# A change to a kernel

A Trainium2 kernel in raw Bass. Each change is traced through the code before it is run; then its result is given, and at the end why.

## The inputs

The reference program's inputs, by name, type and shape:

~~~text
x: float32 [4, 512, 512]
ctx_1024: float32 [4, 512, 256]
L0_attn_weight_qkv: float32 [768, 512]
L0_attn_weight_proj: float32 [512, 512]
L0_xattn_in_proj_w: float32 [512, 256]
L0_xattn_conv_w: float32 [512, 4]
L0_xattn_conv_b: float32 [512]
L0_xattn_x_proj_w: float32 [48, 512]
L0_xattn_dt_proj_w: float32 [512, 16]
L0_xattn_dt_proj_b: float32 [512]
L0_xattn_A_log: float32 [512, 16]
L0_xattn_D: float32 [512]
L0_ffn_lut: float32 [16]
L0_ffn_gate_idx: int32 [1376, 512]
L0_ffn_up_idx: int32 [1376, 512]
L0_ffn_down_idx: int32 [512, 1376]
~~~

## The kernel

This version passes the check below. Parts that the changes do not touch are left out, as marked.

~~~python
import concourse.bass as bass
from concourse import mybir
from contextlib import ExitStack
S, L, H = 4, 512, 512
QT, HD = 4, 32
DM, DI, DS, DR, TAPS = 256, 512, 16, 16, 4
P = 128
LQ = L // S
# ... lines 9 to 16 stand in the diff
EPS = 1e-5
MASKED = -1e30
def decoder_kernel(nc, xT, x, ctxT, wqkvT, wpT, ipT, chan, xpT, dtT, lut, idx, ident_c, headsum_c, spread_c,
                   pick_c, out):
    f32, bf16, i32 = mybir.dt.float32, mybir.dt.bfloat16, mybir.dt.int32
# ... lines 22 to 27 stand in the diff
    top = ExitStack()
    with top:
        def sem(name, ctx=top):
            return ctx.enter_context(nc.semaphore(name))
        ident = top.enter_context(nc.sbuf_tensor("ident", [P, P], f32))
        banks = top.enter_context(nc.psum_tensor("banks", [P, 8, 512], f32))
# ... lines 34 to 36 left out
        rstd = top.enter_context(nc.sbuf_tensor("rstd", [P, 4], f32))
# ... lines 38 to 48 stand in the diff
    ctx = ExitStack()
    with ctx:
        def sb(name, shape, dt=f32):
            return ctx.enter_context(nc.sbuf_tensor(name, shape, dt))
        def sem(name):
            return ctx.enter_context(nc.semaphore(name))
        NH = 4 * QT
        wqkv = sb("wqkv", [P, HT, 6 * P])
        wp = sb("wp", [P, QT, H])
# ... lines 58 to 69 stand in the diff
        score = sb("score", [P, S, S, NH])
        prob = sb("prob", [P, S, S, NH])
# ... lines 72 to 93 stand in the diff
        skip_d = lambda et: ch[:, et, TAPS + 2:TAPS + 3]
        a_log = ch[:, :, TAPS + 3:TAPS + 3 + DS]
# ... lines 96 to 152 stand in the diff
                def load_ctx(m):
# ... lines 154 to 157 left out
                def load_xT(c):
                    if c:
                        sp.wait_ge(q_out, S * c)
                        sp.wait_ge(kv_out, S * c)
                    for t in range(HT):
                        source = xT.rearrange("(t p) (s c l) -> t p s c l", p=P, s=S, c=S)[t, :, :, c, :]
                        sp.dma_start(xT_sb[:, t], source).then_inc(xT_in, 16)
                def load_x(c):
                    if c:
# ... lines 167 to 174 stand in the diff
                        sp.wait_ge(c_stored, 16 * (m + 1))
                    if g >= CR:
                        sp.wait_ge(hc_ready, ET * (g - CR) + ET)
                    sp.dma_start(crep[:, g % CR, :], c_scratch[m, n:n + 1, :].to_broadcast([P, L]))\
                        .then_inc(crep_in[g % CR], 16)
                def store_x1(c):
# ... lines 181 to 190 stand in the diff
                load_ctx(1)
                load_x(0)
# ... lines 193 to 219 stand in the diff
            def _(pe):
# ... lines 221 to 229 stand in the diff
                        pe.wait_ge(kv_ready, S * m + i + 1)
# ... lines 231 to 237 stand in the diff
                        pe.wait_ge(relu_ready, ET * m + i + 1)
                    elif kind == "duT":
                        pe.wait_ge(duT_ready, S * m + i + 1)
                    elif kind == "att":
                        pe.wait_ge(attT_ready, S * m + nth(i) + 1)
                    else:
                        pe.wait_ge(res_ready, S * m + nth(i) + 1)
                def in_proj(m, et, bank):
                    if et == 0:
                        pe.wait_ge(ctx_in, 16 * m + 16)
                    for t in range(DM // P):
                        last = mm(banks[:, bank, :], ip[:, t, et * P:(et + 1) * P], ctx_sb[:, t, :],
                                  start=t == 0, stop=t == DM // P - 1)
                    last.then_inc(inproj_out, 1)
                def project_kv(c, s, bank):
# ... lines 253 to 255 left out
                    for t in range(HT):
                        last = mm(banks[:, bank, 0:2 * P], xT_sb[:, t, s, :], wqkv[:, t, QT * P:6 * P],
                                  start=t == 0, stop=t == HT - 1)
                    last.then_inc(kv_out, 1)
                def project_q(c, s, bank):
                    for t in range(HT):
                        last = mm(banks[:, bank, :], xT_sb[:, t, s, :], wqkv[:, t, 0:QT * P],
                                  start=t == 0, stop=t == HT - 1)
                    last.then_inc(q_out, 1)
                def x_proj(m, bank):
# ... lines 266 to 283 stand in the diff
                    for et in range(ET):
# ... lines 285 to 295 stand in the diff
                    for t in range(QT):
                        last = mm(banks[:, bank, :], attT[:, s, t, :], wp[:, t, :], start=t == 0, stop=t == QT - 1)
                    last.then_inc(proj_out, 1)
                def do_job(job):
                    kind, m, i = job
                    wait_for_bank(job)
                    bank = bank_of(job)
# ... lines 303 to 316 left out
                    elif kind == "att":
                        attention_transposed(m, i, bank)
                    else:
                        project(m, i, bank)
                def input_transposed(k):
# ... lines 322 to 340 stand in the diff
                for k in range(UNITS):
# ... lines 342 to 358 stand in the diff
                A(negA[:], a_log, ACT.Exp).then_inc(negA_ready, 1)
                def keep_in(m, et):
# ... lines 361 to 363 left out
                    A(conv_in[:, et, TAPS - 1:], banks[:, bank_of(("in", m, et)), :], ACT.Copy).then_inc(xp_ready, 1)
                def keep_kv(c, s):
                    if s == 0 and c:
                        act.wait_ge(pv_step, N_PV * c)
                    act.wait_ge(kv_out, S * c + s + 1)
# ... lines 369 to 391 stand in the diff
                        .then_inc(bt_ready, 1)
                def absolute(m, et):
                    if et == 0 and m:
                        act.wait_ge(duT_out, S * m)
                    act.wait_ge(delta_out, ET * m + et + 1)
                    A(expneg[:, et, :], banks[:, bank_of(("dt", m, et)), :], ACT.Abs, bias=dt_b(et))\
                        .then_inc(abs_ready, 1)
# ... lines 399 to 404 left out
                def keep_duT(m, lc):
                    if lc == 0 and m:
                        act.wait_ge(scaled_ready, S * DS * m)
                    act.wait_ge(duT_out, S * m + lc + 1)
                    A(duT[:, lc, :], banks[:, bank_of(("duT", m, lc)), :], ACT.Copy).then_inc(duT_ready, 1)
                def exp_scores(c):
# ... lines 411 to 420 stand in the diff
                    if n == 0:
                        act.wait_ge(duT_ready, S * m + S)
                        act.wait_ge(bt_ready, m + 1)
                    if g >= 2:
                        act.wait_ge(dbu_out, ET * (g - 2) + ET)
# ... lines 426 to 448 left out
                for et in range(ET):
                    absolute(0, et)
                exp_negative(0)
                keep_q(0, 2)
                keep_q(0, 1)
# ... lines 454 to 534 stand in the diff
                                keep_attT(c, 3)
            @block.vector
            def _(dve):
                V = nc.vector
                def conv(m, i):
                    j, et = CONV[i]
# ... lines 541 to 547 stand in the diff
                    else:
                        dve.wait_ge(conv_tap, 16 * m + conv_count(j - 1, et))
                        V.scalar_tensor_tensor(conv_acc[:, et, :], tap, conv_w(et, j), conv_acc[:, et, :],
                                               ALU.mult, ALU.add).then_inc(conv_tap, 1)
# ... lines 552 to 566 left out
                def softplus(m, et):
                    dve.wait_ge(base_ready, m + 1)
                    dve.wait_ge(ln_ready, m + 1)
                    V.tensor_tensor(delta[:, m % 2, et, :], delta[:, m % 2, et, :], relu[:, et, :], ALU.add)\
# ... lines 571 to 577 stand in the diff
                    dve.wait_ge(prod_ready, S * c + nth(i) + 1)
                    V.tensor_reduce(score[:, i, 0:i + 1, :], buf[:, 0:i + 1, :].rearrange("p j (h d) -> p j h d", d=HD),
                                    AX.X, ALU.add).then_inc(score_ready, 1)
# ... lines 581 to 596 left out
                def residual(c, s):
                    dve.wait_ge(proj_out, S * c + nth(s) + 1)
                    if s == S - 1:
                        dve.wait_ge(x_in, 16 * c + 16)
                    V.tensor_tensor(x_sb[:, s, :], banks[:, bank_of(("proj", c, s)), :], x_sb[:, s, :], ALU.add)\
                        .then_inc(res_ready, 1)
                    dve.wait_ge(res_ready, S * c + nth(s) + 1)
                    V.bn_stats(stats[:, s, :], x_sb[:, s, :]).then_inc(stat_ready, 1)
                    dve.wait_ge(stat_ready, S * c + nth(s) + 1)
                    V.bn_aggr(meanvar[:, s, :], stats[:, s, :]).then_inc(mv_ready, 1)
# ... lines 607 to 609 left out
                def mean_shift(c):
                    dve.wait_ge(rstd_ready, c + 1)
                    V.scalar_tensor_tensor(shift[:], meanvar[:, :, 0], -1.0, rstd[:], ALU.mult, ALU.mult)\
                        .then_inc(shift_ready, 1)
                def normalized(c, s):
                    dve.wait_ge(shift_ready, c + 1)
# ... lines 616 to 631 stand in the diff
                V.tensor_scalar(negA[:], negA[:], -1.0, None, ALU.mult).then_inc(setup_done, 1)
# ... lines 633 to 650 left out
                for b in range(S):
                    more = b + 1 < S
                    m = c = b + 1
                    for n in range(DS):
                        for et in range(ET):
                            at = (n, et)
# ... lines 657 to 665 stand in the diff
                                elif at == (1, 1):
# ... lines 667 to 685 left out
                                elif at == (6, 2):
# ... lines 687 to 694 stand in the diff
                                    positive(m, 3)
                                elif at == (8, 0):
                                    one_plus(m)
                                elif at == (8, 1):
# ... lines 699 to 732 stand in the diff
                def head_products(c, i):
# ... lines 734 to 739 stand in the diff
                    shape = [P, i + 1, QT, P]
                    G.tensor_tensor(buf[:, 0:i + 1, :].rearrange("p j (t d) -> p j t d", d=P),
                                    q[:, i, :].rearrange("p (t d) -> p t d", d=P).unsqueeze(1).to_broadcast(shape),
# ... lines 743 to 778 stand in the diff
                        pool.wait_ge(x1_ready, S * c)
                    G.tensor_tensor(rstd[:], vareps[:], minus_half[:], ALU.pow).then_inc(rstd_ready, 1)
                G.memset(minus_half[:], -0.5).then_inc(half_ready, 1)
# ... lines 782 to 784 left out
                for b in range(S):
                    more = b + 1 < S
                    c = b + 1
# ... lines 788 to 810 stand in the diff
    stats, meanvar, vareps, rstd, shift, minus_half = ln
    ctx = ExitStack()
    with ctx:
        def sb(name, shape, dt=f32):
            return ctx.enter_context(nc.sbuf_tensor(name, shape, dt))
        def sem(name):
            return ctx.enter_context(nc.semaphore(name))
# ... lines 818 to 936 left out
                def residual(b):
                    pe.wait_ge(x1_in[b], 16)
                    for lt in range(4):
                        if b:
                            pe.wait_ge(x2_ready, (b - 1) * 4 + lt + 1)
                        mm(banks[:, 2 + lt, :], ident[:], x1b[b][:, lt, :], start=True, stop=False)
                        if lt == 0:
                            pe.wait_ge(gated, b + 1)
                        for et in range(4):
                            last = mm(banks[:, 2 + lt, et * P:(et + 1) * P], yb[b][:, et, lt * P:(lt + 1) * P],
                                      ident[:], start=False, stop=et == 3)
                        last.then_inc(sum_out, 1)
# ... lines 949 to 1278 left out
    xp = arr("L0_xattn_x_proj_w")
# ... lines 1280 to 1284 left out
    rows = np.arange(P)
# ... lines 1286 to 1319 left out
~~~

## The check

Each version is built for the chip and then run in the instruction-level simulator with its race detector on. The run must end, and the outputs must be finite and agree with the reference within bounds. A version can fail by a data race, a semaphore race, a deadlock, NaN or inf, wrong values, a read of memory that it has not written, or a refusal by the build. The simulator fills memory that was never written with NaN and refuses most reads of bytes that still belong to an earlier tile.

## Change 1, to the kernel above

~~~diff
--- before.py
+++ after.py
@@ -9,8 +9,9 @@
 ET = DI // P
 HT = H // P
 CR = 4
-DR_RING = 6
-ST_RING = 6
+DR_RING = 4
+GR = 4
+NB = 4
 F = 1376
 FT = -(-F // P)
 FLAST = F - (FT - 1) * P
@@ -22,6 +23,7 @@
     ALU, ACT, AX = mybir.AluOpType, mybir.ActivationFunctionType, mybir.AxisListType
     x1_scratch = nc.dram_tensor("x1_scratch", [S, L, H], f32, kind="Internal").ap()
     y_scratch = nc.dram_tensor("y_scratch", [S, DI, L], f32, kind="Internal").ap()
+    y2_scratch = nc.dram_tensor("y2_scratch", [S, DI, L], f32, kind="Internal").ap()
     c_scratch = nc.dram_tensor("c_scratch", [S, DS, L], f32, kind="Internal").ap()
     x2_scratch = nc.dram_tensor("x2_scratch", [S, L, H], f32, kind="Internal").ap()
     wd_scratch = nc.dram_tensor("wd_scratch", [FT, P, H], f32, kind="Internal").ap()
@@ -38,11 +40,12 @@
         shift = top.enter_context(nc.sbuf_tensor("shift", [P, 4], f32))
         minus_half = top.enter_context(nc.sbuf_tensor("minus_half", [P, 4], f32))
         stage1(nc, top, ident, banks, (stats, meanvar, vareps, rstd, shift, minus_half), xT, x, ctxT, wqkvT, wpT,
-               ipT, chan, xpT, dtT, ident_c, x1_scratch, y_scratch, c_scratch)
+               ipT, chan, xpT, dtT, ident_c, x1_scratch, y_scratch, y2_scratch,
+               c_scratch)
         stage234(nc, top, ident, banks, (stats, meanvar, vareps, rstd, shift, minus_half), lut, idx,
                  x1_scratch, y_scratch, x2_scratch, wd_scratch, out)
 def stage1(nc, top, ident, banks, ln, xT, x, ctxT, wqkvT, wpT, ipT, chan, xpT, dtT, ident_c, x1_scratch,
-           y_scratch, c_scratch):
+           y_scratch, y2_scratch, c_scratch):
     f32 = mybir.dt.float32
     ALU, ACT, AX = mybir.AluOpType, mybir.ActivationFunctionType, mybir.AxisListType
     stats, meanvar, vareps, rstd, shift, minus_half = ln
@@ -58,12 +61,13 @@
         ip = sb("ip", [P, DM // P, DI])
         ch = sb("ch", [P, ET, TAPS + 3 + DS])
         xp_w = sb("xp_w", [P, ET, 3 * DS])
-        dt_w = sb("dt_w", [DR, DI])
+        dt_w = sb("dt_w", [3 * DS, DI])
         negA = sb("negA", [P, ET, DS])
         ctx_sb = sb("ctx_sb", [P, DM // P, L])
         xT_sb = sb("xT_sb", [P, HT, S, LQ])
         x_sb = sb("x_sb", [P, S, H])
         q = sb("q", [P, S, H])
+        attT = q[:].rearrange("p s (t l) -> p s t l", l=LQ)
         kv = sb("kv", [P, S, 2 * P])
         prod_a = sb("prod_a", [P, 4, H])
         prod_b = sb("prod_b", [P, 3, H])
@@ -72,22 +76,22 @@
         rowmax = sb("rowmax", [P, S, NH])
         rowsum = sb("rowsum", [P, S, NH])
         rowinv = sb("rowinv", [P, S, NH])
-        attT = sb("attT", [P, S, QT, LQ])
         conv_in = sb("conv_in", [P, ET, TAPS - 1 + L])
         conv_acc = sb("conv_acc", [P, ET, L])
         expneg = sb("expneg", [P, ET, L])
-        u = sb("u", [P, 2, ET, L])
+        u = sb("u", [P, ET, L])
         delta = sb("delta", [P, 2, ET, L])
-        bc_rows = sb("bc_rows", [2 * DS, L])
-        dt_lo = sb("dt_lo", [DR, L])
+        bc_dt = sb("bc_dt", [3 * DS, L])
         BT = sb("BT", [P, 2, S, DS])
         duT = sb("duT", [P, S, DI])
         scaled = sb("scaled", [P, 2, S, DI])
         crep = sb("crep", [P, CR, L])
         decay = sb("decay", [P, DR_RING, L])
-        state = sb("state", [P, ST_RING, L])
+        state = sb("state", [P, GR, ET, L])
         relu = conv_in[:, :, TAPS - 1:]
         du = expneg
+        skip = conv_acc
+        b_rows, c_rows, dt_lo = bc_dt[0:DS, :], bc_dt[DS:2 * DS, :], bc_dt[2 * DS:3 * DS, :]
         conv_w = lambda et, j: ch[:, et, j:j + 1]
         conv_b = lambda et: ch[:, et, TAPS:TAPS + 1]
         dt_b = lambda et: ch[:, et, TAPS + 1:TAPS + 2]
@@ -96,57 +100,61 @@
         (ip_in, ch_in, wqkv_in, w_in, ctx_in, xT_in, x_in, negA_ready, setup_done, half_ready, inproj_out, xp_ready,
          conv_tap, u_ready, xproj_out, bc_ready, bt_out, bt_ready, delta_out, abs_ready, expneg_ready, relu_ready,
          onep_ready, ln_ready, corr_ready, base_ready, delta_ready, du_ready, duT_out, duT_ready, scaled_ready,
-         decay_ready, dbu_out, scan_ready, hc_ready, nsum_done, y_ready, kv_out, kv_ready, q_out, q_ready, prod_ready,
+         decay_ready, dbu_out, scan_ready, hc_ready, skip_ready, y_init, even_sum, odd_sum, kv_out, kv_ready, q_out, q_ready, prod_ready,
          score_ready, max_ready, sub_ready, exp_ready, sum_ready, inv_ready, prob_ready, pv_step, att_out, attT_ready,
          proj_out, res_ready, stat_ready, mv_ready, ve_ready, rstd_ready, shift_ready, x1_ready, c_stored, x1_out,
          y_out) = [sem(n) for n in (
              "ip_in ch_in wqkv_in w_in ctx_in xT_in x_in negA_ready setup_done half_ready inproj_out xp_ready "
              "conv_tap u_ready xproj_out bc_ready bt_out bt_ready delta_out abs_ready expneg_ready relu_ready "
              "onep_ready ln_ready corr_ready base_ready delta_ready du_ready duT_out duT_ready scaled_ready "
-             "decay_ready dbu_out scan_ready hc_ready nsum_done y_ready kv_out kv_ready q_out q_ready prod_ready "
+             "decay_ready dbu_out scan_ready hc_ready skip_ready y_init even_sum odd_sum kv_out kv_ready q_out q_ready prod_ready "
              "score_ready max_ready sub_ready exp_ready sum_ready inv_ready prob_ready pv_step att_out attT_ready "
              "proj_out res_ready stat_ready mv_ready ve_ready rstd_ready shift_ready x1_ready c_stored x1_out "
              "y_out").split()]
         crep_in = [sem(f"crep_in{r}") for r in range(CR)]
         UN = DS * ET
         UNITS = S * UN
-        LAG = 4
         N_W = 4
         DOWN = (3, 2, 1, 0)
         nth = lambda s: S - 1 - s
-        PV = ([(3, j) for j in range(4)] + [(3, "half"), (3, "sum")] + [(2, j) for j in range(3)]
-              + [(2, "half"), (2, "sum")] + [(1, 0), (1, 1), (1, "sum"), (0, 0)])
-        PV_DONE = {3: PV.index((3, "sum")) + 1, 2: PV.index((2, "sum")) + 1, 1: PV.index((1, "sum")) + 1,
-                   0: len(PV)}
+        PV = [(i, j) for i in DOWN for j in range(i + 1)]
         N_PV = len(PV)
+        pv_done = lambda i: sum(k + 1 for k in DOWN if k >= i)
         CONV = [(0, 0), (0, 1), (1, 0), (1, 1), (0, 2), (2, 0), (0, 3), (2, 1), (1, 2), (3, 0), (1, 3), (3, 1), (2, 2),
                 (2, 3), (3, 2), (3, 3)]
         conv_count = lambda j, et: CONV.index((j, et)) + 1
         RAMP_JOBS = ([("in", 0, et) for et in range(ET)] + [("kv", 0, s) for s in range(S)] + [("q", 0, 3)]
                      + [("xp", 0, 0), ("bt", 0, 0)] + [("dt", 0, et) for et in range(ET)]
                      + [("q", 0, 2), ("q", 0, 1), ("q", 0, 0)] + [("duT", 0, lc) for lc in range(S)])
-        EARLY_ATT = {(2, 0): 3, (2, 2): 2, (3, 0): 1, (3, 2): 0}
-        JOBS_AT = {(0, 1): ("in", 0), (0, 3): ("in", 1), (1, 1): ("in", 2), (1, 3): ("in", 3),
-                   (2, 1): ("kv", 0), (2, 3): ("kv", 1), (3, 1): ("kv", 2), (3, 3): ("kv", 3),
-                   (4, 1): ("q", 3), (5, 1): ("xp", 0), (5, 3): ("bt", 0),
+        EARLY_ATT = {(1, 0): 3, (1, 2): 2}
+        JOBS_AT = {(0, 2): ("in", 0), (0, 3): ("in", 1), (1, 1): ("in", 2), (1, 3): ("in", 3),
+                   (2, 0): ("att", 1), (2, 1): ("kv", 0), (2, 2): ("att", 0), (2, 3): ("kv", 1),
+                   (3, 1): ("kv", 2), (3, 3): ("kv", 3),
+                   (4, 0): ("proj", 3), (4, 2): ("proj", 2), (5, 0): ("proj", 1), (5, 1): ("xp", 0),
+                   (5, 2): ("proj", 0), (5, 3): ("bt", 0),
                    (6, 0): ("dt", 0), (6, 1): ("dt", 1), (6, 3): ("dt", 2), (7, 0): ("dt", 3),
-                   (7, 2): ("q", 2), (8, 1): ("q", 1), (9, 1): ("q", 0),
-                   (10, 1): ("proj", 3), (11, 1): ("proj", 2), (12, 1): ("proj", 1), (13, 1): ("proj", 0),
-                   (13, 3): ("duT", 0), (14, 0): ("duT", 1), (14, 1): ("duT", 2), (14, 2): ("duT", 3),
-                   (15, 0): ("att", 3), (15, 1): ("att", 2), (15, 2): ("att", 1), (15, 3): ("att", 0)}
+                   (7, 2): ("q", 3), (8, 1): ("q", 2), (9, 1): ("q", 1), (9, 3): ("q", 0),
+                   (12, 2): ("duT", 0), (13, 0): ("duT", 1), (13, 2): ("duT", 2), (14, 0): ("duT", 3),
+                   (15, 2): ("att", 3)}
+        LATE_ATT = {(0, 1): 2}
         def jobs_of(b, n, et):
             out = []
             if b == 0 and (n, et) in EARLY_ATT:
                 out.append(("att", 0, EARLY_ATT[n, et]))
             if (n, et) in JOBS_AT:
                 kind, i = JOBS_AT[n, et]
-                if kind == "proj":
+                if kind == "proj" or kind == "att" and i < 2:
                     out.append((kind, b, i))
                 elif b + 1 < S:
                     out.append((kind, b + 1, i))
+            if b and (n, et) in LATE_ATT:
+                out.append(("att", b, LATE_ATT[n, et]))
             return out
         ORDERED = RAMP_JOBS + [job for b in range(S) for n in range(DS) for et in range(ET) for job in jobs_of(b, n, et)]
-        bank_of = lambda job: 2 + ORDERED.index(job) % 2
+        bank_of = lambda job: NB + ORDERED.index(job) % (8 - NB)
+        def group_sum(g):
+            b, n = divmod(g, DS)
+            return (odd_sum if n % 2 else even_sum), 16 * (DS // 2 * b + n // 2 + 1)
         with nc.Block() as block:
             @block.sync
             def _(sp):
@@ -167,8 +175,8 @@
                         sp.wait_ge(x1_out, 16 * c)
                     sp.dma_start(x_sb[:], x.rearrange("s (c p) h -> p s c h", p=P)[:, :, c, :]).then_inc(x_in, 16)
                 def store_c(m):
-                    sp.wait_ge(bc_ready, 2 * m + 1)
-                    sp.dma_start(c_scratch[m], bc_rows[DS:2 * DS, :]).then_inc(c_stored, 16)
+                    sp.wait_ge(bc_ready, m + 1)
+                    sp.dma_start(c_scratch[m], c_rows).then_inc(c_stored, 16)
                 def repeat_c(g):
                     m, n = divmod(g, DS)
                     if n == 0:
@@ -181,10 +189,13 @@
                     sp.wait_ge(x1_ready, S * c + S)
                     sp.dma_start(x1_scratch.rearrange("s (c p) h -> p s c h", p=P)[:, :, c, :], x_sb[:])\
                         .then_inc(x1_out, 16)
-                def store_y(m):
-                    sp.wait_ge(y_ready, ET * m + ET)
-                    sp.dma_start(y_scratch.rearrange("b (t p) l -> p b t l", p=P)[:, m], u[:, m % 2])\
-                        .then_inc(y_out, 16)
+                def store_skip(m):
+                    sp.wait_ge(skip_ready, ET * m + ET)
+                    sp.dma_start(y_scratch.rearrange("b (t p) l -> p b t l", p=P)[:, m], skip[:]).then_inc(y_init, 16)
+                def store_first_odd(m):
+                    sp.wait_ge(hc_ready, UN * m + 2 * ET)
+                    sp.dma_start(y2_scratch.rearrange("b (t p) l -> p b t l", p=P)[:, m],
+                                 state[:, (DS * m + 1) % GR]).then_inc(odd_sum, 16)
                 sp.dma_start(ip[:], ipT.rearrange("(t p) n -> p t n", p=P)).then_inc(ip_in, 16)
                 load_ctx(0)
                 load_xT(0)
@@ -193,27 +204,28 @@
                 store_c(0)
                 for g in range(CR - 1):
                     repeat_c(g)
+                store_skip(0)
                 for b in range(S):
                     for n in range(DS):
                         g = DS * b + n + CR - 1
-                        if n == 0:
-                            if b == 0:
-                                load_xT(1)
-                            else:
-                                store_x1(b - 1)
-                        if n == 1 and b:
-                            load_x(b)
-                            store_y(b - 1)
+                        if n == 0 and b == 0:
+                            load_xT(1)
                         if n == 3 and b + 2 < S:
                             load_ctx(b + 2)
                         if n == 6 and b + 1 < S:
                             store_c(b + 1)
                         if n == 11 and b + 2 < S:
                             load_xT(b + 2)
+                        if n == 11 and b + 1 < S:
+                            store_skip(b + 1)
+                        if n == 13:
+                            store_x1(b)
+                        if n == 15 and b + 1 < S:
+                            load_x(b + 1)
                         if g < DS * S:
                             repeat_c(g)
-                store_x1(S - 1)
-                store_y(S - 1)
+                        if n == 2:
+                            store_first_odd(b)
                 sp.wait_ge(x1_out, 16 * S)
                 sp.wait_ge(y_out, 16 * S)
             @block.tensor
@@ -221,9 +233,9 @@
                 mm = nc.tensor.matmul
                 def wait_for_bank(job):
                     at = ORDERED.index(job)
-                    if at < 2:
+                    if at < 8 - NB:
                         return
-                    kind, m, i = ORDERED[at - 2]
+                    kind, m, i = ORDERED[at - 8 + NB]
                     if kind == "in":
                         pe.wait_ge(xp_ready, ET * m + i + 1)
                     elif kind == "kv":
@@ -231,7 +243,7 @@
                     elif kind == "q":
                         pe.wait_ge(q_ready, S * m + nth(i) + 1)
                     elif kind == "xp":
-                        pe.wait_ge(bc_ready, 2 * m + 2)
+                        pe.wait_ge(bc_ready, m + 1)
                     elif kind == "bt":
                         pe.wait_ge(bt_ready, m + 1)
                     elif kind == "dt":
@@ -266,18 +278,18 @@
                     pe.wait_ge(w_in, 16 * N_W)
                     pe.wait_ge(u_ready, ET * m + ET)
                     for et in range(ET):
-                        last = mm(banks[0:3 * DS, bank, :], xp_w[:, et, :], u[:, m % 2, et, :],
+                        last = mm(banks[0:3 * DS, bank, :], xp_w[:, et, :], u[:, et, :],
                                   start=et == 0, stop=et == ET - 1)
                     last.then_inc(xproj_out, 1)
                 def b_transposed(m, bank):
-                    pe.wait_ge(bc_ready, 2 * m + 1)
+                    pe.wait_ge(bc_ready, m + 1)
                     for lc in range(S):
                         last = nc.tensor.transpose(banks[:, bank, lc * DS:(lc + 1) * DS],
-                                                   bc_rows[0:DS, lc * LQ:(lc + 1) * LQ], ident[0:DS, 0:DS])
+                                                   b_rows[:, lc * LQ:(lc + 1) * LQ], ident[0:DS, 0:DS])
                     last.then_inc(bt_out, 1)
                 def delta_mm(m, et, bank):
-                    pe.wait_ge(bc_ready, 2 * m + 2)
-                    mm(banks[:, bank, :], dt_w[:, et * P:(et + 1) * P], dt_lo[:], start=True, stop=True)\
+                    pe.wait_ge(bc_ready, m + 1)
+                    mm(banks[:, bank, :], dt_w[2 * DS:3 * DS, et * P:(et + 1) * P], dt_lo, start=True, stop=True)\
                         .then_inc(delta_out, 1)
                 def du_transposed(m, lc, bank):
                     pe.wait_ge(du_ready, ET * m + ET)
@@ -285,11 +297,13 @@
                         last = nc.tensor.transpose(banks[:, bank, et * P:(et + 1) * P],
                                                    du[:, et, lc * LQ:(lc + 1) * LQ], ident[:])
                     last.then_inc(duT_out, 1)
-                def attention_transposed(c, s, bank):
-                    pe.wait_ge(pv_step, N_PV * c + PV_DONE[s])
+                def attention_transposed(c, i, bank):
+                    buf = prod_a if i in (3, 1) else prod_b
+                    pe.wait_ge(pv_step, N_PV * c + pv_done(i))
                     for t in range(QT):
-                        last = nc.tensor.transpose(banks[:, bank, t * LQ:(t + 1) * LQ], q[:, s, t * P:(t + 1) * P],
-                                                   ident[:])
+                        for j in range(i + 1):
+                            last = mm(banks[:, bank, t * LQ:(t + 1) * LQ], buf[:, j, t * P:(t + 1) * P], ident[:],
+                                      start=j == 0, stop=j == i)
                     last.then_inc(att_out, 1)
                 def project(c, s, bank):
                     pe.wait_ge(attT_ready, S * c + nth(s) + 1)
@@ -322,19 +336,12 @@
                     g, et = divmod(k, ET)
                     if et == 0:
                         pe.wait_ge(scaled_ready, S * g + S)
-                    if k >= 2:
-                        pe.wait_ge(scan_ready, k - 1)
+                    if k >= NB:
+                        pe.wait_ge(scan_ready, k - NB + 1)
                     for lc in range(S):
-                        last = nc.tensor.transpose(banks[:, k % 2, lc * LQ:(lc + 1) * LQ],
+                        last = nc.tensor.transpose(banks[:, k % NB, lc * LQ:(lc + 1) * LQ],
                                                    scaled[:, g % 2, lc, et * P:(et + 1) * P], ident[:])
                     last.then_inc(dbu_out, 1)
-                def add_to_sum(k):
-                    b, n, et = k // UN, k // ET % DS, k % ET
-                    if n == 0 and b:
-                        pe.wait_ge(y_ready, ET * (b - 1) + et + 1)
-                    pe.wait_ge(hc_ready, k + 1)
-                    mm(banks[:, 4 + et, :], ident[:], state[:, k % ST_RING, :], start=n == 0, stop=n == DS - 1)\
-                        .then_inc(nsum_done, 1)
                 pe.wait_ge(ip_in, 16)
                 for job in RAMP_JOBS:
                     do_job(job)
@@ -342,17 +349,13 @@
                     input_transposed(k)
                     for job in jobs_of(k // UN, k // ET % DS, k % ET):
                         do_job(job)
-                    if k >= LAG:
-                        add_to_sum(k - LAG)
-                for k in range(UNITS - LAG, UNITS):
-                    add_to_sum(k)
             @block.scalar
             def _(act):
                 A = nc.scalar.activation
                 act.dma_start(ch[:], chan).then_inc(ch_in, 16)
                 act.dma_start(wqkv[:], wqkvT.rearrange("(t p) n -> p t n", p=P)).then_inc(wqkv_in, 16)
                 act.dma_start(xp_w[:], xpT.rearrange("(t p) n -> p t n", p=P)).then_inc(w_in, 16)
-                act.dma_start(dt_w[:], dtT).then_inc(w_in, 16)
+                act.dma_start(dt_w[2 * DS:3 * DS, :], dtT).then_inc(w_in, 16)
                 act.dma_start(ident[:], ident_c).then_inc(w_in, 16)
                 act.dma_start(wp[:], wpT.rearrange("(t p) n -> p t n", p=P)).then_inc(w_in, 16)
                 act.wait_ge(ch_in, 16)
@@ -369,23 +372,27 @@
                     A(kv[:, s, :], banks[:, bank_of(("kv", c, s)), 0:2 * P], ACT.Copy).then_inc(kv_ready, 1)
                 def keep_q(c, s):
                     if s == S - 1 and c:
-                        act.wait_ge(att_out, S * c)
+                        act.wait_ge(proj_out, S * c)
                     act.wait_ge(q_out, S * c + nth(s) + 1)
                     A(q[:, s, :], banks[:, bank_of(("q", c, s)), :], ACT.Copy).then_inc(q_ready, 1)
                 def silu_u(m):
-                    if m >= 2:
-                        act.wait_ge(y_out, 16 * (m - 1))
+                    if m:
+                        act.wait_ge(du_ready, ET * m)
+                        act.wait_ge(skip_ready, ET * m)
                     for et in range(ET):
                         act.wait_ge(conv_tap, 16 * m + conv_count(TAPS - 1, et))
-                        A(u[:, m % 2, et, :], conv_acc[:, et, :], ACT.Silu).then_inc(u_ready, 1)
+                        A(u[:, et, :], conv_acc[:, et, :], ACT.Silu).then_inc(u_ready, 1)
                 def keep_bc(m):
-                    bank = bank_of(("xp", m, 0))
                     if m:
                         act.wait_ge(c_stored, 16 * m)
                         act.wait_ge(bt_out, m)
+                        act.wait_ge(delta_out, ET * m)
                     act.wait_ge(xproj_out, m + 1)
-                    A(bc_rows[:], banks[0:2 * DS, bank, :], ACT.Copy).then_inc(bc_ready, 1)
-                    A(dt_lo[:], banks[2 * DS:3 * DS, bank, :], ACT.Copy).then_inc(bc_ready, 1)
+                    A(bc_dt[:], banks[0:3 * DS, bank_of(("xp", m, 0)), :], ACT.Copy).then_inc(bc_ready, 1)
+                def skip_term(m):
+                    act.wait_ge(ln_ready, m + 1)
+                    for et in range(ET):
+                        A(skip[:, et, :], u[:, et, :], ACT.Copy, scale=skip_d(et)).then_inc(skip_ready, 1)
                 def keep_bt(m):
                     act.wait_ge(bt_out, m + 1)
                     A(BT[:, m % 2].rearrange("p c n -> p (c n)"), banks[:, bank_of(("bt", m, 0)), 0:S * DS], ACT.Copy)\
@@ -411,10 +418,8 @@
                     act.wait_ge(sub_ready, c + 1)
                     A(prob[:], prob[:], ACT.Exp, scale=float(HD) ** -0.5).then_inc(exp_ready, 1)
                 def keep_attT(c, s):
-                    if s == S - 1 and c:
-                        act.wait_ge(proj_out, S * c)
                     act.wait_ge(att_out, S * c + nth(s) + 1)
-                    A(attT[:, s].rearrange("p t l -> p (t l)"), banks[:, bank_of(("att", c, s)), :], ACT.Copy)\
+                    A(attT[:, s], banks[:, bank_of(("att", c, s)), :].rearrange("p (t l) -> p t l", l=LQ), ACT.Copy)\
                         .then_inc(attT_ready, 1)
                 def scale_input(g):
                     m, n = divmod(g, DS)
@@ -454,81 +459,76 @@
                 log_onep(0)
                 keep_q(0, 0)
                 act.wait_ge(setup_done, 3)
-                for et in range(S):
-                    keep_duT(0, et)
+                for lc in range(S):
+                    keep_duT(0, lc)
                 scale_input(0)
                 decays(0)
                 exp_scores(0)
+                skip_term(0)
                 for b in range(S):
                     more = b + 1 < S
                     m = c = b + 1
                     for n in range(DS):
+                        g = DS * b + n + 1
                         if more:
                             if n == 1:
                                 keep_in(m, 1)
                             elif n == 2:
                                 keep_in(m, 3)
-                            elif n == 3:
-                                if b == 0:
-                                    keep_attT(0, 2)
-                                keep_kv(c, 1)
-                            elif n == 4:
-                                if b == 0:
-                                    keep_attT(0, 0)
-                                keep_kv(c, 3)
-                                silu_u(m)
                             elif n == 6:
                                 keep_bt(m)
+                                absolute(m, 0)
                             elif n == 7:
                                 absolute(m, 2)
                                 absolute(m, 3)
                                 exp_negative(m)
                             elif n == 8:
                                 log_onep(m)
-                        if b and n == 0:
-                            for s in DOWN[1:]:
-                                keep_attT(b, s)
-                        g = DS * b + n + 1
+                            elif n == 9:
+                                skip_term(m)
+                            elif n == 10:
+                                keep_q(c, 0)
+                        if n == 2 and b == 0:
+                            keep_attT(0, 3)
+                            keep_attT(0, 2)
+                        if n == 3:
+                            keep_attT(b, 1)
+                            if more:
+                                keep_kv(c, 1)
+                        if n == 4 and more:
+                            keep_kv(c, 3)
+                            silu_u(m)
                         if g < DS * S and n < DS - 1:
                             scale_input(g)
-                        if more:
-                            if n == 6:
-                                absolute(m, 0)
-                            elif n == 14:
-                                keep_duT(m, 0)
-                                keep_duT(m, 1)
-                        if g < DS * S and n < DS - 1:
                             decays(g)
+                        if n == 0 and b:
+                            keep_attT(b, 2)
+                        if n == 2 and more:
+                            keep_kv(c, 0)
+                        if n == 3:
+                            keep_attT(b, 0)
+                            if more:
+                                keep_kv(c, 2)
                         if more:
                             if n == 0:
                                 keep_in(m, 0)
                             elif n == 1:
                                 keep_in(m, 2)
-                            elif n == 2:
-                                if b == 0:
-                                    keep_attT(0, 3)
-                                keep_kv(c, 0)
-                            elif n == 3:
-                                if b == 0:
-                                    keep_attT(0, 1)
-                                keep_kv(c, 2)
-                            elif n == 4:
-                                keep_q(c, 3)
                             elif n == 5:
                                 keep_bc(m)
                             elif n == 6:
                                 absolute(m, 1)
                             elif n == 7:
+                                keep_q(c, 3)
+                            elif n == 8:
                                 keep_q(c, 2)
-                            elif n == 8:
+                            elif n == 9:
                                 keep_q(c, 1)
-                            elif n == 9:
-                                keep_q(c, 0)
-                            elif n == 11:
+                            elif n == 12:
                                 exp_scores(c)
                             elif n == 14:
-                                keep_duT(m, 2)
-                                keep_duT(m, 3)
+                                for lc in range(S):
+                                    keep_duT(m, lc)
                             elif n == 15:
                                 scale_input(g)
                                 decays(g)
@@ -541,7 +541,7 @@
                     tap = conv_in[:, et, j:j + L]
                     if j == 0:
                         if et == 0 and m:
-                            dve.wait_ge(ln_ready, m)
+                            dve.wait_ge(y_init, 16 * m)
                         dve.wait_ge(xp_ready, ET * m + et + 1)
                         V.tensor_scalar(conv_acc[:, et, :], tap, conv_w(et, 0), conv_b(et), ALU.mult, ALU.add)\
                             .then_inc(conv_tap, 1)
@@ -571,7 +571,7 @@
                         .then_inc(delta_ready, 1)
                 def delta_u(m, et):
                     dve.wait_ge(delta_ready, ET * m + et + 1)
-                    V.tensor_tensor(du[:, et, :], delta[:, m % 2, et, :], u[:, m % 2, et, :], ALU.mult)\
+                    V.tensor_tensor(du[:, et, :], delta[:, m % 2, et, :], u[:, et, :], ALU.mult)\
                         .then_inc(du_ready, 1)
                 def head_sums(c, i):
                     buf = prod_a if i in (3, 1) else prod_b
@@ -616,16 +616,14 @@
                     V.tensor_scalar(x_sb[:, s, :], x_sb[:, s, :], rstd[:, s:s + 1], shift[:, s:s + 1],
                                     ALU.mult, ALU.add).then_inc(x1_ready, 1)
                 def scan(k):
+                    g, et = divmod(k, ET)
+                    if et == 0 and g >= GR:
+                        summed, count = group_sum(g - GR)
+                        dve.wait_ge(summed, count)
                     dve.wait_ge(dbu_out, k + 1)
                     dve.wait_ge(decay_ready, k + 1)
-                    if k >= ST_RING:
-                        dve.wait_ge(nsum_done, k - ST_RING + 1)
-                    V.tensor_tensor_scan(state[:, k % ST_RING, :], decay[:, k % DR_RING, :], banks[:, k % 2, :], 0.0,
+                    V.tensor_tensor_scan(state[:, g % GR, et, :], decay[:, k % DR_RING, :], banks[:, k % NB, :], 0.0,
                                          ALU.mult, ALU.add).then_inc(scan_ready, 1)
-                def skip_add(b, et):
-                    dve.wait_ge(nsum_done, UN * b + UN - ET + et + 1)
-                    V.scalar_tensor_tensor(u[:, b % 2, et, :], u[:, b % 2, et, :], skip_d(et), banks[:, 4 + et, :],
-                                           ALU.mult, ALU.add).then_inc(y_ready, 1)
                 V.memset(conv_in[:, :, 0:TAPS - 1], 0.0).then_inc(setup_done, 1)
                 V.memset(score[:], MASKED).then_inc(setup_done, 1)
                 dve.wait_ge(negA_ready, 1)
@@ -657,9 +655,6 @@
                             scan(UN * b + ET * n + et)
                             if b == 0 and at == (0, 0):
                                 softmax_quotient(0)
-                            if b:
-                                if at in ((0, 2), (0, 3), (1, 0), (1, 1)):
-                                    skip_add(b - 1, (et + 2) % 4)
                             if more:
                                 if at == (1, 0):
                                     conv(m, 0)
@@ -687,8 +682,6 @@
                                     positive(m, 0)
                                 elif at == (6, 3):
                                     positive(m, 1)
-                                elif at == (7, 0):
-                                    head_sums(c, 3)
                                 elif at == (7, 1):
                                     positive(m, 2)
                                 elif at == (7, 2):
@@ -699,34 +692,28 @@
                                     correction(m)
                                 elif at == (8, 2):
                                     softplus_base(m)
-                                elif at == (8, 3):
-                                    head_sums(c, 2)
                                 elif n == 9:
                                     softplus(m, et)
                                 elif n == 10:
                                     delta_u(m, et)
-                                    if et == 2:
-                                        head_sums(c, 1)
-                                elif at == (11, 0):
+                                    if et in (0, 3):
+                                        head_sums(c, 3 if et == 0 else 2)
+                                elif at == (11, 1):
+                                    head_sums(c, 1)
+                                elif at == (11, 2):
                                     head_sums(c, 0)
-                                elif at == (11, 1):
+                                elif at == (11, 3):
                                     softmax_difference(c)
-                                elif at == (12, 0):
+                                elif at == (13, 0):
                                     softmax_quotient(c)
-                            if at in ((10, 2), (11, 2), (12, 2), (13, 2)):
-                                residual(b, 13 - n)
-                            elif at == (15, 0):
+                            if at in ((4, 2), (5, 0), (5, 2), (6, 0)):
+                                residual(b, {(4, 2): 3, (5, 0): 2, (5, 2): 1, (6, 0): 0}[at])
+                            elif at == (7, 0):
                                 variance(b)
-                            elif at == (15, 1):
+                            elif at == (8, 3):
                                 mean_shift(b)
-                            elif at == (15, 2):
-                                normalized(b, 0)
-                                normalized(b, 1)
-                            elif at == (15, 3):
-                                normalized(b, 2)
-                                normalized(b, 3)
-                for et in range(ET):
-                    skip_add(S - 1, et)
+                            elif n == 12:
+                                normalized(b, et)
             @block.gpsimd
             def _(pool):
                 G = nc.gpsimd
@@ -734,6 +721,8 @@
                     buf = prod_a if i in (3, 1) else prod_b
                     if i == S - 1:
                         pool.wait_ge(kv_ready, S * c + S)
+                        if c:
+                            pool.wait_ge(att_out, S * c)
                     if i < 2:
                         pool.wait_ge(score_ready, S * c + nth(i + 2) + 1)
                     pool.wait_ge(q_ready, S * c + nth(i) + 1)
@@ -743,36 +732,42 @@
                                     kv[:, 0:i + 1, 0:P].unsqueeze(2).to_broadcast(shape), ALU.mult)\
                         .then_inc(prod_ready, 1)
                 def weighted_values(c, at):
-                    i, what = PV[at]
+                    i, j = PV[at]
                     buf = prod_a if i in (3, 1) else prod_b
                     if at == 0:
                         pool.wait_ge(prob_ready, c + 1)
-                    if what in ("half", "sum"):
-                        pool.wait_ge(pv_step, N_PV * c + at)
-                    if i == 3 and what == "half":
-                        G.tensor_tensor(buf[:, 0:2, :], buf[:, 0:2, :], buf[:, 2:4, :], ALU.add).then_inc(pv_step, 1)
-                    elif what == "half":
-                        G.tensor_tensor(buf[:, 0, :], buf[:, 0, :], buf[:, 2, :], ALU.add).then_inc(pv_step, 1)
-                    elif what == "sum":
-                        G.tensor_tensor(q[:, i, :], buf[:, 0, :], buf[:, 1, :], ALU.add).then_inc(pv_step, 1)
-                    else:
-                        j = what
-                        if (i, j) == (1, 0):
-                            pool.wait_ge(pv_step, N_PV * c + PV_DONE[3])
-                        shape = [P, QT, 4, HD]
-                        dst = q[:, 0, :] if i == 0 else buf[:, j, :]
-                        G.tensor_tensor(dst.rearrange("p (t g d) -> p t g d", t=QT, d=HD),
-                                        prob[:, i, j, :].rearrange("p (t g) -> p t g", g=4).unsqueeze(3)
-                                        .to_broadcast(shape),
-                                        kv[:, j, P:2 * P].rearrange("p (g d) -> p g d", d=HD).unsqueeze(1)
-                                        .to_broadcast(shape), ALU.mult).then_inc(pv_step, 1)
+                    if i < 2 and j == 0:
+                        pool.wait_ge(att_out, S * c + nth(i + 2) + 1)
+                    shape = [P, QT, 4, HD]
+                    G.tensor_tensor(buf[:, j, :].rearrange("p (t g d) -> p t g d", t=QT, d=HD),
+                                    prob[:, i, j, :].rearrange("p (t g) -> p t g", g=4).unsqueeze(3)
+                                    .to_broadcast(shape),
+                                    kv[:, j, P:2 * P].rearrange("p (g d) -> p g d", d=HD).unsqueeze(1)
+                                    .to_broadcast(shape), ALU.mult).then_inc(pv_step, 1)
                 def output_product(k):
                     g, et = divmod(k, ET)
                     if et == 0:
                         pool.wait_ge(crep_in[g % CR], 16 * (g // CR) + 16)
                     pool.wait_ge(scan_ready, k + 1)
-                    G.tensor_tensor(state[:, k % ST_RING, :], state[:, k % ST_RING, :], crep[:, g % CR, :], ALU.mult)\
+                    G.tensor_tensor(state[:, g % GR, et, :], state[:, g % GR, et, :], crep[:, g % CR, :], ALU.mult)\
                         .then_inc(hc_ready, 1)
+                def add_group(g):
+                    b, n = divmod(g, DS)
+                    if n == 1:
+                        return
+                    summed, count = group_sum(g)
+                    pool.wait_ge(hc_ready, ET * g + ET)
+                    if n == 0:
+                        pool.wait_ge(y_init, 16 * b + 16)
+                    else:
+                        pool.wait_ge(summed, count - 16)
+                    total = y2_scratch if n % 2 else y_scratch
+                    pool.dma_start(total.rearrange("b (t p) l -> p b t l", p=P)[:, b], state[:, g % GR],
+                                   accum_op=ALU.add).then_inc(summed, 16)
+                def add_odd_sum(b):
+                    pool.wait_ge(even_sum, 8 * DS * (b + 1))
+                    pool.wait_ge(odd_sum, 8 * DS * (b + 1))
+                    pool.dma_start(y_scratch[b], y2_scratch[b], accum_op=ALU.add).then_inc(y_out, 16)
                 def inverse_root(c):
                     pool.wait_ge(ve_ready, c + 1)
                     if c:
@@ -788,23 +783,32 @@
                     for n in range(DS):
                         for et in range(ET):
                             at = (n, et)
-                            output_product(UN * b + ET * n + et)
-                            if b == 0 and 1 <= ET * n + et:
-                                for at_pv in range(2 * (ET * n + et) - 2, min(2 * (ET * n + et), N_PV)):
-                                    weighted_values(0, at_pv)
+                            k = UN * b + ET * n + et
+                            output_product(k)
+                            if et == 1 and k >= ET:
+                                add_group(k // ET - 1)
+                            if b == 0 and k and 2 * k - 2 < N_PV:
+                                weighted_values(0, 2 * k - 2)
+                                weighted_values(0, 2 * k - 1)
+                            if b and at in ((0, 1), (0, 2), (0, 3)):
+                                weighted_values(b, 6 + et)
+                            if b and at == (4, 0):
+                                add_odd_sum(b - 1)
                             if more:
-                                if at == (5, 1):
+                                if at == (8, 1):
                                     head_products(c, 3)
-                                elif at == (8, 0):
+                                elif at == (9, 1):
                                     head_products(c, 2)
-                                elif at == (9, 1):
+                                elif at == (10, 1):
                                     head_products(c, 1)
-                                elif at == (10, 1):
+                                elif at == (10, 3):
                                     head_products(c, 0)
-                                elif 0 <= 4 * (n - 12) + et - 1 < N_PV:
-                                    weighted_values(c, 4 * (n - 12) + et - 1)
-                            if at == (15, 0):
+                                elif 0 <= ET * (n - 13) + et - 2 < 7:
+                                    weighted_values(c, ET * (n - 13) + et - 2)
+                            if at == (7, 2):
                                 inverse_root(b)
+                add_group(DS * S - 1)
+                add_odd_sum(S - 1)
 def stage234(nc, top, ident, banks, ln, lut, idx, x1_scratch, y_scratch, x2_scratch, wd_scratch, out):
     f32, f32r, i32 = mybir.dt.float32, mybir.dt.float32r, mybir.dt.int32
     ALU, ACT, AX = mybir.AluOpType, mybir.ActivationFunctionType, mybir.AxisListType
~~~

### Trace

1. Hunks, in order.
 - DR_RING goes 6→4. ST_RING is replaced by GR=4, and NB=4 scan banks appear.
 - y2_scratch is added and threaded through `stage1`.
 - dt_w grows to 48 rows. attT becomes a view of q. u loses its double buffer. bc_rows and dt_lo merge into bc_dt. state becomes [P,4,4,512]. skip aliases conv_acc.
 - nsum_done and y_ready are replaced by skip_ready, y_init, even_sum and odd_sum.
 - PV, the job tables and bank_of (banks 4 to 7) change. group_sum is new.
 - SP: store_y is replaced by store_skip and store_first_odd; store_x1 and load_x move.
 - PE: waits look four jobs back, attention sums through matmuls, and add_to_sum goes.
 - ACT: one bc copy, skip_term, and a moved order.
 - DVE: conv waits y_init, scan waits group sums, skip_add goes, and the attention and norm slots move.
 - Pool: weighted_values is shortened; add_group and add_odd_sum issue accumulating DMAs.

2. Space per partition: u −8 KiB, attT −8, dt_lo −2, decay −4, state +20 (32 against 12). The net is −2 KiB, so space closes.

3. Is `dt_w[2*DS:3*DS]` against `dt_lo` legal? Both operands start at partition 32 with K=16. The ACT copy of 48 partitions starts at 0 on both sides. `c_rows` starts at partition 16 but only a DMA reads it. The DMA writing dt_w fills rows 32 to 47, exactly those read, and w_in covers it. Accumulating DMAs are issued from GpSimd, with f32 on both sides; the Trainium skill's DMA page requires GpSimd for them. Closed.

4. Do PSUM banks collide? Scan uses k%4, banks 0 to 3. Transpose k waits `scan_ready, k - NB + 1`: k=4 waits 1, k=255 waits 252. Jobs use banks 4 to 7 and wait for the evacuation of the job four back. The attention groups per t are opened and closed one after another at disjoint columns, so a cleared bit never precedes an add onto a finished group. Closed.

5. Does the early attention deadlock?
 - PV has 10 entries: i=3 ends at 4, i=2 at 7, i=1 at 9, i=0 at 10.
 - Pool at k=4 runs entries 6 and 7. Entry 7 (1,0) waits att_out 1. PE supplies it at (1,0), needing pv_step 4, scan_ready 1 and bank predecessor duT 2.
 - Pool at k=5 runs entry 9 and waits att_out 2. PE at k=6 needs scan_ready 3, pv_step 7 and predecessor ("in",1,0), kept by ACT in n=0. DVE has passed scan 3 by then.
 - att 1 at (2,0) waits attT_ready 1, which ACT gives in n=2 after keep_in(1,3). That job is at (1,3), earlier on PE.
 - For c≥1, entries 0 to 6 run from (13,2) to (15,0). att 3 sits at (15,2) and att 2 at (0,1), and entries 7 to 9 at (0,1) to (0,3) wait for them. The kept copies are `keep_attT(c, 3)` at the end of n=15 and keep_attT(b,2) in n=0.
 No cycle appears.

6. Is q overwritten while still read? keep_attT(c,3) writes q[:,3] after att_out, which follows prob_ready and so all head products. keep_q waits `proj_out, S*c`, the last reader of attT. prod_a and prod_b are rewritten by head_products only after `att_out, S * c`. Closed.

7. u and skip. silu_u(m) waits du_ready ET*m and skip_ready ET*m. x_proj's read was finished before keep_bc(m−1) on ACT. conv(m) waits `y_init, 16 * m`, so the skip store has been read out. skip_term(m) waits only ln_ready before writing conv_acc. silu's read lies before ln_ready on ACT. Whether `correction` or `one_plus` uses conv_acc is in left-out lines (552 to 566), so that stays undecided.

8. SP order. store_x1(b) at n=13 waits for normalized at n=12. crep rows up to 16b+15 are already issued, so Pool is not starved. residual runs from (4,2) to (6,0), variance at (7,0), Pool's root at (7,2) and mean_shift at (8,3). No cycle.

9. even_sum and odd_sum counts. Each batch gives 8 even increments (n=0..14) and 8 odd ones (n=1 by SP, n=3..15 by Pool), of 16 each. group_sum(15) = odd 128, group_sum(17) = odd 144, group_sum(63) = odd 512. The totals match add_odd_sum's 128(b+1), so no wait lacks increments.

10. Is every increment of odd_sum ordered after the one before it?
 - Inside a batch yes: add_group(3) waits odd_sum 16 (`count - 16`), add_group(5) waits 32, and so on.
 - At the batch border, Pool issues add_group(15) at (b=1, n=0, et=1) after odd_sum ≥ 112; its completion makes 128.
 - SP issues store_first_odd(1) after `sp.wait_ge(hc_ready, UN * m + 2 * ET)`, that is 72. It has no odd_sum wait.
 - Does hc_ready 72 imply add_group(15) finished? It implies Pool passed output_product(71), hence that the DMA was issued, and that scan group 17 ran. That scan waited group_sum(13) = odd 112, not 128.
 - The first waits for 128 are scan group 19's and add_odd_sum(0) at (4,0), both after group 17. Nothing on SP waits for either before the store.
 So two DMAs, one on SP's queue and one on Pool's, can be in flight on odd_sum together.

11. Consequence. With the semaphore at 112, DVE's scan(76) waits `odd_sum >= 128`. Either DMA's 16 can meet it, or a mixture. If the SP store lands first, DVE overwrites state slot 3 while add_group(15) still reads it, and add_odd_sum(0) may read y2_scratch[0] before its last add. The Trainium skill's DMA page warns of exactly this: two DMAs in flight sharing one semaphore let a wait pass early, and different issuing engines give no order. Borders b=2 and b=3 repeat it at 256 and 384.

12. even_sum at the border: add_group(16) takes the branch `pool.wait_ge(y_init, 16 * b + 16)` and skips `count - 16`. add_group(14), issued in group 15, is awaited only by scan group 18, which waits 128, while add_group(16) is issued in group 17. The same ambiguity exists, here on one queue. The DMA page does not order completions on one queue either.

13. y_out: the four increments are awaited only as the full 64 by SP, so order does not matter. y_init: store_skip(m+1) follows skip_term(m+1), which follows conv(m+1)'s wait on y_init 16(m+1). Closed.

14. Weighing. The waits at 128, 256 and 384 can be met by increments of different DMAs. The structure does not depend on the schedule, although a normal run's timing may let the older DMA land first and keep values right. The data overwrites of step 11 follow from the same missing order and come second. The undecided conv_acc question ranks below. The forecast is a semaphore race on odd_sum, or on even_sum just before it, at the first batch border.

Verdict before the run: it fails with a semaphore race (chance of passing: 20 in 100).

### Result

The version was refused by the build.

~~~text
AssertionError: dma_start(accum_op=add): each DMA descriptor would accumulate 16384 source elements, over the DGE compute engine's limit of 2048 (NEURON_ISA_TPB_DMA_MAX_CCE_ELEMENT); on TRN2 such a descriptor aborts, hangs or returns wrong sums. Pass max_dma_last_dim=8192 (bytes) or smaller to split the rows.
  line 42, in decoder_kernel: stage1(nc, top, ident, banks, (stats, meanvar, vareps, rstd, shift, minus_half), xT, x, ctxT, wqkvT, wpT,
  line 717, in stage1: @block.gpsimd
  line 796, in _: add_odd_sum(b - 1)
  line 770, in add_odd_sum: pool.dma_start(y_scratch[b], y2_scratch[b], accum_op=ALU.add).then_inc(y_out, 16)
~~~

## Trying a fix

The build refuses `add_odd_sum`, which the change introduced. `y_scratch[b]` and `y2_scratch[b]` are contiguous 512 by 512 blocks: 262144 elements, which over 16 pieces give the message's 16384 per descriptor, against its limit of 2048. `add_group` is not affected: its `state` run is 2048 elements per partition and its DRAM rows hold 512. The repair must split the copy; 8192 bytes are 2048 f32 elements, so `max_dma_last_dim=8192` at this one call meets the limit exactly. Step 3 looked at engine and dtype only. The gaps of steps 10 and 12 lie behind this refusal and are closed too: the first odd store must wait for `8 * DS * m`, and the first even add of a batch for `count - 16`.

~~~diff
--- before.py
+++ after.py
@@ -195,4 +195,6 @@
                 def store_first_odd(m):
                     sp.wait_ge(hc_ready, UN * m + 2 * ET)
+                    if m:
+                        sp.wait_ge(odd_sum, 8 * DS * m)
                     sp.dma_start(y2_scratch.rearrange("b (t p) l -> p b t l", p=P)[:, m],
                                  state[:, (DS * m + 1) % GR]).then_inc(odd_sum, 16)
@@ -760,5 +762,5 @@
                     if n == 0:
                         pool.wait_ge(y_init, 16 * b + 16)
-                    else:
+                    if g:
                         pool.wait_ge(summed, count - 16)
                     total = y2_scratch if n % 2 else y_scratch
@@ -768,5 +770,6 @@
                     pool.wait_ge(even_sum, 8 * DS * (b + 1))
                     pool.wait_ge(odd_sum, 8 * DS * (b + 1))
-                    pool.dma_start(y_scratch[b], y2_scratch[b], accum_op=ALU.add).then_inc(y_out, 16)
+                    pool.dma_start(y_scratch[b], y2_scratch[b], accum_op=ALU.add,
+                                   max_dma_last_dim=8192).then_inc(y_out, 16)
                 def inverse_root(c):
                     pool.wait_ge(ve_ready, c + 1)
~~~

The build should accept pieces of 2048 elements. Each later increment of `odd_sum` and `even_sum` now follows those that an earlier wait counted. The new waits at 128, 256 and 384 are fed by `add_group(15)` and `add_group(14)` and their successors, issued earlier on Pool, so no cycle arises. The main remaining risk is step 7: `skip_term` overwrites `conv_acc` after `ln_ready` alone, while a left-out DVE line may still read it. Chance of passing: 62 in 100.

The patched version stopped with an error in the simulator.

~~~text
RuntimeError: Attempt to update semaphore #138 odd_sum in software dma but it must start at 0 and instead its value is 16
~~~

### A second try, on top of the first

The first fault is gone: the build accepts the split copy, and a fault it hid now shows. The simulator stops at `odd_sum` (#138): a software DMA wants it 0 at first use, but finds 16. `store_first_odd(0)`, on SP's hardware queue, gives those 16; `add_group(3)`, the first Pool DMA on it, waits for them. The change made both queues share it. The store needs its own semaphore, `odd_init`, awaited by scan group 16b+5 and `add_group(16b+3)`. Then Pool gives seven odd increments a batch: `group_sum` counts 7b + n//2, `add_odd_sum` waits 112(b+1). The first try's SP wait must go: 128 would hang. Printed `even_sum`, `y_init` and `y_out` increments each use one queue. Step 7's `conv_acc`, likely read by `correction`, gets a precautionary `base_ready` wait.

~~~diff
--- before.py
+++ after.py
@@ -101,5 +101,5 @@
          conv_tap, u_ready, xproj_out, bc_ready, bt_out, bt_ready, delta_out, abs_ready, expneg_ready, relu_ready,
          onep_ready, ln_ready, corr_ready, base_ready, delta_ready, du_ready, duT_out, duT_ready, scaled_ready,
-         decay_ready, dbu_out, scan_ready, hc_ready, skip_ready, y_init, even_sum, odd_sum, kv_out, kv_ready, q_out, q_ready, prod_ready,
+         decay_ready, dbu_out, scan_ready, hc_ready, skip_ready, y_init, even_sum, odd_init, odd_sum, kv_out, kv_ready, q_out, q_ready, prod_ready,
          score_ready, max_ready, sub_ready, exp_ready, sum_ready, inv_ready, prob_ready, pv_step, att_out, attT_ready,
          proj_out, res_ready, stat_ready, mv_ready, ve_ready, rstd_ready, shift_ready, x1_ready, c_stored, x1_out,
@@ -108,5 +108,5 @@
              "conv_tap u_ready xproj_out bc_ready bt_out bt_ready delta_out abs_ready expneg_ready relu_ready "
              "onep_ready ln_ready corr_ready base_ready delta_ready du_ready duT_out duT_ready scaled_ready "
-             "decay_ready dbu_out scan_ready hc_ready skip_ready y_init even_sum odd_sum kv_out kv_ready q_out q_ready prod_ready "
+             "decay_ready dbu_out scan_ready hc_ready skip_ready y_init even_sum odd_init odd_sum kv_out kv_ready q_out q_ready prod_ready "
              "score_ready max_ready sub_ready exp_ready sum_ready inv_ready prob_ready pv_step att_out attT_ready "
              "proj_out res_ready stat_ready mv_ready ve_ready rstd_ready shift_ready x1_ready c_stored x1_out "
@@ -155,5 +155,7 @@
         def group_sum(g):
             b, n = divmod(g, DS)
-            return (odd_sum if n % 2 else even_sum), 16 * (DS // 2 * b + n // 2 + 1)
+            if n == 1:
+                return odd_init, 16 * b + 16
+            return (odd_sum if n % 2 else even_sum), 16 * ((DS // 2 - n % 2) * b + n // 2 + 1 - n % 2)
         with nc.Block() as block:
             @block.sync
@@ -195,8 +197,6 @@
                 def store_first_odd(m):
                     sp.wait_ge(hc_ready, UN * m + 2 * ET)
-                    if m:
-                        sp.wait_ge(odd_sum, 8 * DS * m)
                     sp.dma_start(y2_scratch.rearrange("b (t p) l -> p b t l", p=P)[:, m],
-                                 state[:, (DS * m + 1) % GR]).then_inc(odd_sum, 16)
+                                 state[:, (DS * m + 1) % GR]).then_inc(odd_init, 16)
                 sp.dma_start(ip[:], ipT.rearrange("(t p) n -> p t n", p=P)).then_inc(ip_in, 16)
                 load_ctx(0)
@@ -393,4 +393,5 @@
                     A(bc_dt[:], banks[0:3 * DS, bank_of(("xp", m, 0)), :], ACT.Copy).then_inc(bc_ready, 1)
                 def skip_term(m):
+                    act.wait_ge(base_ready, m + 1)
                     act.wait_ge(ln_ready, m + 1)
                     for et in range(ET):
@@ -762,5 +763,7 @@
                     if n == 0:
                         pool.wait_ge(y_init, 16 * b + 16)
-                    if g:
+                    if n == 3:
+                        pool.wait_ge(odd_init, 16 * b + 16)
+                    if count > 16:
                         pool.wait_ge(summed, count - 16)
                     total = y2_scratch if n % 2 else y_scratch
@@ -769,5 +772,5 @@
                 def add_odd_sum(b):
                     pool.wait_ge(even_sum, 8 * DS * (b + 1))
-                    pool.wait_ge(odd_sum, 8 * DS * (b + 1))
+                    pool.wait_ge(odd_sum, (8 * DS - 16) * (b + 1))
                     pool.dma_start(y_scratch[b], y2_scratch[b], accum_op=ALU.add,
                                    max_dma_last_dim=8192).then_inc(y_out, 16)
~~~

Pool's first DMA on `odd_sum` now finds it at 0. At each border `add_group(16b+3)` waits for all 112b earlier counts, and the next SP store follows `hc_ready` of a group past both waits on `odd_init`, so neither semaphore should race. The new `base_ready` wait at n=9 follows the DVE's (8,2), so it should not deadlock. What remains is an error later in the run than this stop, in left-out lines or in the values. Chance of passing: 66 in 100.

The patched version passed the check.

The run confirms that the patch cures the faults for the check; the patched version was not run on a chip. Whether the `base_ready` wait is needed is not shown: it rests on left-out lines and adds order that may be superfluous. Nor were the waits at the batch borders tested alone. Nothing the change set out to do is given up.

## Why change 1 failed

The first limit is the message's own. Before the change no accumulating DMA existed here: `add_to_sum` summed in PSUM through matmuls, so the limit could not bear on these lines.

The second fault has its own rule, in the Trainium skill's DMA page: dedicate one semaphore to DMA use, and let it be 0 at its first use. The message applies this to a software DMA: the first one on `odd_sum` found it already raised by a hardware queue and was refused. Ordering the two DMAs does not help, because the wait that orders them holds the Pool DMA until the SP store has raised the value to 16. The old code kept clear of this too: no Pool DMA signalled a sum, and `nsum_done` was raised by matmuls.

On a chip. The build refuses this version, so no program exists and nothing reaches a chip.

The trace in hindsight. Step 3 went wrong. It wrote "Accumulating DMAs are issued from GpSimd, with f32 on both sides" and ended "Closed": engine and dtype were checked, descriptor size was not. Step 13 came back to `y_out` but only counted its increments.

Step 9 printed the second fault without seeing it: "n=1 by SP, n=3..15 by Pool". It checked the totals, not who raises the semaphore first.

The forecast race of steps 10 to 12 never came to a test: the first run stopped in the build, and the first try, which already had the border waits, stopped in the first batch. Its main counts hold: `group_sum(13)` is 112, `group_sum(15)` is 128, and the SP store waits only on `hc_ready`. Step 12's "is awaited only by scan group 18" is false, since `add_odd_sum(0)` also waits for `even_sum` 128, but that wait comes later still. The patched version orders both borders.

Step 14 ranked the race first without asking whether the build would accept every new DMA.

To carry over. When a change adds a DMA with `accum_op`, work out the contiguous run left after dims merge and the sixteen-way split, and compare its element count with 2048. A whole contiguous DRAM slice on both sides is the case to suspect. Then list who raises each DMA semaphore: the first Pool DMA that raises a semaphore must find it at 0.
